# A change to a kernel

A Trainium2 kernel in Tile for eight cores. Each change is traced through the code before it is run; then its result is given, and at the end why.

## The inputs

From the reference program:

~~~python
kernel_name = 'mk_seq_postln_d1_jaxref_r4_1cc643'
_drawn_inputs = setup_float32
def setup_float32(seed: int=0):
    np.random.seed(seed)
    _w = jnp.asarray
    def _L0_attn_setup():
        import jax, jax.numpy as jnp
        import numpy as np
        B, T, C = (4, 512, 256)
        H = 16
        D = C // H
        key = jax.random.key(0)
        k1, k2, k3, k4, k5 = jax.random.split(key, 5)
        s = 0.02
        return {'x': jax.random.normal(k1, (B, T, C), dtype=jnp.float32), 'Wqkv': jax.random.normal(k2, (C, 3 * C), dtype=jnp.float32) * s, 'bqkv': jnp.zeros((3 * C,), dtype=jnp.float32), 'Wout': jax.random.normal(k3, (C, C), dtype=jnp.float32) * s, 'bout': jnp.zeros((C,), dtype=jnp.float32)}
    _L0_attn_in = _L0_attn_setup()
    def _L0_ffn_setup():
        import jax, jax.numpy as jnp
        import numpy as np
        D_IN, D_HID = (256, 1024)
        def _ternary(key, shape):
            return jax.random.randint(key, shape, -1, 2).astype(jnp.float32)
        def _tlin(x, w, s):
            return jnp.einsum('bsi,oi->bso', x, w) * s
        key = jax.random.key(0)
        ks = jax.random.split(key, 12)
        inv = lambda fan: 1.0 / np.sqrt(fan).astype(np.float32)
        return {'x': jax.random.normal(ks[0], (4, 512, D_IN), dtype=jnp.float32), 'w1_w': _ternary(ks[1], (D_HID, D_IN)), 'w1_s': jax.random.uniform(ks[2], (D_HID,), dtype=jnp.float32) * inv(D_IN), 'w2_w': _ternary(ks[3], (D_HID, D_IN)), 'w2_s': jax.random.uniform(ks[4], (D_HID,), dtype=jnp.float32) * inv(D_IN), 'h1_w': _ternary(ks[5], (D_HID, D_HID)), 'h1_s': jax.random.uniform(ks[6], (D_HID,), dtype=jnp.float32) * inv(D_HID), 'h2_w': _ternary(ks[7], (D_HID, D_HID)), 'h2_s': jax.random.uniform(ks[8], (D_HID,), dtype=jnp.float32) * inv(D_HID), 'w3_w': _ternary(ks[9], (D_IN, D_HID)), 'w3_s': jax.random.uniform(ks[10], (D_IN,), dtype=jnp.float32) * inv(D_HID)}
    _L0_ffn_in = _L0_ffn_setup()
    _d = {'L0_attn_x': _L0_attn_in['x'], 'L0_attn_Wqkv': _L0_attn_in['Wqkv'], 'L0_attn_bqkv': _L0_attn_in['bqkv'], 'L0_attn_Wout': _L0_attn_in['Wout'], 'L0_attn_bout': _L0_attn_in['bout'], 'L0_ffn_w1_w': _L0_ffn_in['w1_w'], 'L0_ffn_w1_s': _L0_ffn_in['w1_s'], 'L0_ffn_w2_w': _L0_ffn_in['w2_w'], 'L0_ffn_w2_s': _L0_ffn_in['w2_s'], 'L0_ffn_h1_w': _L0_ffn_in['h1_w'], 'L0_ffn_h1_s': _L0_ffn_in['h1_s'], 'L0_ffn_h2_w': _L0_ffn_in['h2_w'], 'L0_ffn_h2_s': _L0_ffn_in['h2_s'], 'L0_ffn_w3_w': _L0_ffn_in['w3_w'], 'L0_ffn_w3_s': _L0_ffn_in['w3_s']}
    _x0 = _d['L0_attn_x']
    _d['L0_attn_x'] = jax.random.normal(jax.random.fold_in(jax.random.key(0), 1), (16, 512, 256), dtype=_x0.dtype)
    del _x0
    return _d
def setup_float32(seed=0):
    import zlib
    import numpy as np
    out = dict(_drawn_inputs(seed))
    spreads = {'L0_attn_bqkv': (0.0, 0.1), 'L0_attn_bout': (0.0, 0.1)}
    factors = {'L0_attn_Wqkv': 4.786,
     'L0_ffn_w1_w': 8.0,
     'L0_ffn_w1_s': 8.0,
     'L0_ffn_w2_w': 8.0,
     'L0_ffn_w2_s': 8.0,
     'L0_ffn_h1_w': 8.0,
     'L0_ffn_h1_s': 8.0,
     'L0_ffn_h2_w': 8.0,
     'L0_ffn_h2_s': 8.0,
     'L0_ffn_w3_w': 8.0,
     'L0_ffn_w3_s': 8.0}
    for name, (base, spread) in spreads.items():
        noise = np.random.default_rng([zlib.crc32(name.encode()), seed]).standard_normal(out[name].shape)
        drawn = base * np.exp(spread * noise) if base else spread * noise
        out[name] = jnp.asarray(drawn.astype(out[name].dtype))
    for name, factor in factors.items():
        out[name] = (out[name] * factor).astype(out[name].dtype)
    return out
def setup_inputs():
    return {k: jnp.asarray(v).astype(jnp.bfloat16) for k, v in setup_float32(0).items()}
~~~

## The kernel

This version passes the check below.

~~~python
import concourse.tile as tile
from concourse import bass, masks, mybir
BF = mybir.dt.bfloat16
F32 = mybir.dt.float32
I32 = mybir.dt.int32
ACT = mybir.ActivationFunctionType
ALU = mybir.AluOpType
AX = mybir.AxisListType
GROUPS = [list(range(8))]
SAFE = (4.0 * 60.0) ** 2
def input_shard_spec():
    return {"L0_attn_x": (("core_a", "core_b", "hbm"), None, None)}
def run(*gens):
    gens = [g for g in gens if g is not None]
    while gens:
        for g in list(gens):
            try:
                next(g)
            except StopIteration:
                gens.remove(g)
def kernel(tc, ins, outs):
    nc = tc.nc
    out = outs[0]
    with (
        tc.sbuf_pool(name="const", bufs=1) as cp,
        tc.sbuf_pool(name="work", bufs=2) as wp,
        tc.psum_pool(name="ps_s", bufs=1) as ps_s,
        tc.psum_pool(name="ps_v", bufs=1) as ps_v,
        tc.psum_pool(name="ps_m", bufs=3) as ps_m,
    ):
        Kernel(nc, tc, ins, out, cp, wp, ps_s, ps_v, ps_m).build()
class Kernel:
    def __init__(self, nc, tc, ins, out, cp, wp, ps_s, ps_v, ps_m):
        self.nc, self.tc, self.ins, self.out = nc, tc, ins, out
        self.cp, self.wp, self.ps_s, self.ps_v, self.ps_m = cp, wp, ps_s, ps_v, ps_m
    def mm_bank(self, dtype=F32, cols=512):
        return self.ps_m.tile([128, cols], dtype, name="mm", tag="mm")
    def setup(self):
        nc, cp, ins = self.nc, self.cp, self.ins
        x = ins["L0_attn_x"].flatten_outer_dims() if hasattr(ins["L0_attn_x"], "flatten_outer_dims") else ins["L0_attn_x"][:, :, :].flatten_outer_dims()
        self.xT = cp.tile([128, 2, 1024], BF, name="xT")
        nc.sync.dma_start_transpose(self.xT[:], x)
        wqkv = cp.tile([128, 2, 768], BF, name="wqkv")
        nc.scalar.dma_start(out=wqkv[:], in_=ins["L0_attn_Wqkv"][:, :].rearrange("(k p) n -> p k n", p=128))
        rows = cp.tile([1, 32 * 32], BF, name="rows")
        nc.vector.memset(rows[:], 0.0)
        rv = rows[:].rearrange("o (h d) -> o h d", d=32)
        nc.vector.memset(rv[:, 16:32, 16:17], 1.0)
        b = ins["L0_attn_bqkv"]
        nc.scalar.dma_start(out=rv[:, :, 0:16], in_=b[0:512].rearrange("(o h d) -> o h d", o=1, d=16))
        bv = cp.tile([128, 256], BF, name="bv")
        nc.gpsimd.dma_start(out=bv[:], in_=b[512:768].partition_broadcast(128))
        self.bv = bv
        self.x_sb = cp.tile([128, 2, 4, 256], BF, name="x_sb")
        nc.scalar.dma_start(out=self.x_sb[:], in_=x.rearrange("(b t p) c -> p b t c", p=128, b=2))
        self.w1T = cp.tile([128, 2, 1024], BF, name="w1T")
        self.w2T = cp.tile([128, 2, 1024], BF, name="w2T")
        self.h1T = cp.tile([128, 8, 1024], BF, name="h1T")
        self.h2T = cp.tile([128, 8, 1024], BF, name="h2T")
        w3T = cp.tile([128, 8, 256], BF, name="w3T")
        for t, n in ((self.w1T, "w1_w"), (self.w2T, "w2_w"), (self.h1T, "h1_w"), (self.h2T, "h2_w"), (w3T, "w3_w")):
            nc.sync.dma_start_transpose(t[:], ins["L0_ffn_" + n][:, :])
        self.wout = cp.tile([128, 2, 256], BF, name="wout")
        nc.gpsimd.dma_start(out=self.wout[:], in_=ins["L0_attn_Wout"][:, :].rearrange("(k p) n -> p k n", p=128))
        bo = cp.tile([128, 256], BF, name="bo")
        nc.gpsimd.dma_start(out=bo[:], in_=ins["L0_attn_bout"][:].partition_broadcast(128))
        srow = cp.tile([32, 128], BF, name="srow")
        for i, n in enumerate(("w1_s", "w2_s", "h1_s", "h2_s")):
            nc.gpsimd.dma_start(out=srow[8 * i : 8 * i + 8, :], in_=ins["L0_ffn_" + n][:].rearrange("(m p) -> m p", p=128))
        s3 = cp.tile([128, 256], BF, name="s3")
        nc.gpsimd.dma_start(out=s3[:], in_=ins["L0_ffn_w3_s"][:].partition_broadcast(128))
        self.wqk = cp.tile([128, 2, 32, 32], BF, name="wqk")
        nc.vector.memset(self.wqk[:, 0, :, 16:32], 0.0)
        nc.vector.memset(self.wqk[:, 1, :, 16:32], 0.0)
        wv = wqkv[:].rearrange("p k (h d) -> p k h d", d=16)
        for k in range(2):
            nc.vector.tensor_copy(self.wqk[:, k, :, 0:16], wv[:, k, 0:32, :])
        self.wv = wqkv
        self.ident = cp.tile([128, 128], BF, name="ident")
        masks.make_identity(nc, self.ident[:])
        one = cp.tile([1, 1], BF, name="one")
        nc.vector.memset(one[:], 1.0)
        pb = self.mm_bank()
        for m in range(8):
            nc.tensor.matmul(pb[:, m : m + 1], lhsT=rows[:, m * 128 : m * 128 + 128], rhs=one[:], start=True, stop=True)
        self.bqk = cp.tile([128, 8], F32, name="bqk")
        nc.vector.tensor_copy(self.bqk[:], pb[:, 0:8])
        pt = self.mm_bank(BF, 1024)
        nc.tensor.transpose(pt[:, 0:32], srow[:], self.ident[0:32, 0:32])
        self.sc = cp.tile([128, 4, 8], F32, name="sc")
        nc.vector.tensor_copy(self.sc[:], pt[:, 0:32].rearrange("p (a m) -> p a m", a=4))
        self.half1 = cp.tile([128, 8], F32, name="half1")
        nc.vector.tensor_scalar(self.half1[:], self.sc[:, 0, :], 0.5, None, op0=ALU.mult)
        self.s12 = cp.tile([128, 8], F32, name="s12")
        nc.vector.tensor_tensor(self.s12[:], self.half1[:], self.sc[:, 1, :], op=ALU.mult)
        self.eps = cp.tile([128, 2], F32, name="eps")
        nc.gpsimd.memset(self.eps[:], -0.5)
        self.xb = cp.tile([128, 2, 4, 256], F32, name="xb")
        for bb in range(2):
            for t in range(4):
                nc.gpsimd.tensor_tensor(self.xb[:, bb, t, :], self.x_sb[:, bb, t, :], bo[:], op=ALU.add)
        self.w3s = cp.tile([128, 8, 256], BF, name="w3s")
        for k in range(8):
            nc.gpsimd.tensor_tensor(self.w3s[:, k, :], w3T[:, k, :], s3[:], op=ALU.mult)
        self.blk = cp.tile([128, 32], BF, name="blk")
        nc.gpsimd.memset(self.blk[:], 0.0)
        for j in range(4):
            nc.gpsimd.memset(self.blk[32 * j : 32 * j + 32, j : j + 1], 1.0)
        self.mx = cp.tile([128, 2, 4], F32, name="mx")
        self.qT = [cp.tile([128, 4, 2, 128], BF, name=f"qT{c}") for c in range(4)]
        self.kT = [cp.tile([128, 4, 2, 128], BF, name=f"kT{c}") for c in range(4)]
        self.vA = [[cp.tile([128, 16, 17], BF, name=f"vA{b}{c}") for c in range(4)] for b in range(2)]
        for b_ in range(2):
            for c in range(4):
                nc.gpsimd.memset(self.vA[b_][c][:, :, 16:17], 1.0)
        self.x1 = [cp.tile([128, 2, 256], BF, name=f"x1_{c}") for c in range(4)]
        self.x1T = [cp.tile([128, 2, 256], BF, name=f"x1T_{c}") for c in range(4)]
        self.every = [cp.tile([128, 8, 2, 256], BF, name=f"every{c}") for c in range(4)]
        self.oc = [cp.tile([128, 2, 256], BF, name=f"oc{c}") for c in range(4)]
    def qkv(self, c):
        nc = self.nc
        xv = self.xT[:].rearrange("p k (b t q) -> p k b t q", b=2, t=4)
        wq = self.wqk[:].rearrange("p k h d -> p k (h d)")
        for mp in range(4):
            ps = self.mm_bank()
            for i in range(2):
                m = 2 * mp + i
                for k in range(2):
                    nc.tensor.matmul(
                        ps[:, i * 256 : i * 256 + 256], lhsT=wq[:, k, m * 128 : m * 128 + 128], rhs=xv[:, k, :, c, :], start=k == 0, stop=k == 1
                    )
            for i in range(2):
                m = 2 * mp + i
                dst = (self.qT if m < 4 else self.kT)[c][:, m % 4, :, :]
                src = ps[:, i * 256 : i * 256 + 256].rearrange("p (b q) -> p b q", b=2)
                if i == 0:
                    nc.scalar.activation(dst, src, ACT.Identity, bias=self.bqk[:, m : m + 1])
                else:
                    nc.vector.tensor_scalar(dst, src, self.bqk[:, m : m + 1], None, op0=ALU.add)
        ps = self.mm_bank()
        for b in range(2):
            for k in range(2):
                nc.tensor.matmul(
                    ps[:, b * 256 : b * 256 + 256], lhsT=xv[:, k, b, c, :], rhs=self.wv[:, k, 512:768], start=k == 0, stop=k == 1
                )
        for b in range(2):
            nc.vector.tensor_tensor(
                self.vA[b][c][:, :, 0:16],
                ps[:, b * 256 : b * 256 + 256].rearrange("p (h d) -> p h d", d=16),
                self.bv[:].rearrange("p (h d) -> p h d", d=16),
                op=ALU.add,
            )
    def norms(self, c):
        nc = self.nc
        ps = self.mm_bank()
        for i, t in enumerate((self.qT, self.kT)):
            sq = self.wp.tile([128, 4, 256], BF, name="sq", tag="sq")
            flat = t[c][:].rearrange("p g b q -> p g (b q)")
            nc.vector.tensor_tensor(sq[:], flat, flat, op=ALU.mult)
            for g in range(4):
                nc.tensor.matmul(
                    ps[32 * g : 32 * g + 32, i * 256 : i * 256 + 256], lhsT=self.blk[:], rhs=sq[:, g, :], start=True, stop=True, tile_position=(0, 32 * g)
                )
        nc.vector.tensor_reduce(self.mx[:, :, c], ps[:].rearrange("p (i q) -> p i q", i=2), axis=AX.X, op=ALU.max)
    def check(self):
        nc, cp = self.nc, self.cp
        m2 = cp.tile([128, 2], F32, name="m2")
        nc.vector.tensor_reduce(m2[:], self.mx[:], axis=AX.X, op=ALU.max)
        pr = cp.tile([128, 1], F32, name="pr")
        nc.vector.tensor_tensor(pr[:], m2[:, 0:1], m2[:, 1:2], op=ALU.mult)
        ok = cp.tile([128, 1], BF, name="ok")
        nc.vector.tensor_scalar(ok[:], pr[:], SAFE, None, op0=ALU.is_le)
        ones = cp.tile([128, 1], BF, name="ones")
        nc.vector.memset(ones[:], 1.0)
        ps = self.mm_bank()
        nc.tensor.matmul(ps[0:1, 0:1], lhsT=ok[:], rhs=ones[:], start=True, stop=True)
        cnt = cp.tile([1, 1], I32, name="cnt")
        nc.vector.tensor_copy(cnt[:], ps[0:1, 0:1])
        return nc.values_load(cnt[0:1, 0:1], min_val=0, max_val=128)
    def true_max(self):
        nc, wp = self.nc, self.wp
        cm = wp.tile([128, 128], F32, name="cm", tag="cm", bufs=1)
        nc.gpsimd.memset(cm[:], 0.0)
        nc.gpsimd.affine_select(out=cm[:], in_=cm[:], pattern=[[-1, 128]], compare_op=ALU.is_ge, fill=-3.0e38, base=0, channel_multiplier=1)
        for t in range(4):
            for b in range(2):
                neg = wp.tile([128, 16], F32, name="neg", tag="neg")
                for h in range(16):
                    g, j = h // 4, h % 4
                    ps = self.mm_bank()
                    for kt in range(t + 1):
                        nc.tensor.matmul(
                            ps[:, kt * 128 : kt * 128 + 128],
                            lhsT=self.qT[t][32 * j : 32 * j + 32, g, b, :],
                            rhs=self.kT[kt][32 * j : 32 * j + 32, g, b, :],
                            start=True, stop=True, tile_position=(32 * j, 0),
                        )
                    s = wp.tile([128, 512], F32, name="s_row", tag="s_row", bufs=1)
                    if t:
                        nc.vector.tensor_copy(s[:, 0 : t * 128], ps[:, 0 : t * 128])
                    nc.vector.tensor_tensor(s[:, t * 128 : t * 128 + 128], ps[:, t * 128 : t * 128 + 128], cm[:], op=ALU.add)
                    nc.vector.tensor_reduce(neg[:, h : h + 1], s[:, 0 : t * 128 + 128], axis=AX.X, op=ALU.max, negate=True)
                wide = wp.tile([128, 4, 4, 32], BF, name="wide", tag="wide", bufs=1)
                nc.vector.memset(wide[:], 0.0)
                nc.vector.tensor_copy(wide[:, :, :, 16], neg[:].rearrange("p (g j) -> p g j", g=4))
                pt = self.mm_bank(BF, 1024)
                wf = wide[:].rearrange("p g j d -> p g (j d)")
                for g in range(4):
                    nc.tensor.transpose(pt[:, g * 128 : g * 128 + 128], wf[:, g, :], self.ident[:])
                nc.vector.tensor_tensor(
                    self.qT[t][:, :, b, :], self.qT[t][:, :, b, :], pt[:, 0:512].rearrange("p (g q) -> p g q", g=4), op=ALU.add
                )
    def attn(self, t):
        nc, wp = self.nc, self.wp
        yT = wp.tile([128, 2, 2, 128], BF, name="yT", tag="yT")
        for b in range(2):
            pT = []
            for kt in range(t + 1):
                p = wp.tile([128, 16, 128], BF, name="pT", tag="pT", bufs=8)
                pT.append(p)
                S = [self.ps_s.tile([128, 2, 512], F32, name=f"S{i}", tag=f"S{i}") for i in range(2)]
                for g in range(4):
                    for j in range(4):
                        nc.tensor.matmul(
                            S[j // 2][:, j % 2, g * 128 : g * 128 + 128],
                            lhsT=self.kT[kt][32 * j : 32 * j + 32, g, b, :],
                            rhs=self.qT[t][32 * j : 32 * j + 32, g, b, :],
                            start=True, stop=True, tile_position=(32 * j, 0),
                        )
                for i in range(2):
                    pv = p[:, 8 * i : 8 * i + 8, :]
                    nc.scalar.activation(pv.rearrange("p h q -> p (h q)"), S[i][:].rearrange("p j n -> p (j n)"), ACT.Exp, scale=0.25)
                    if kt == t:
                        nc.gpsimd.affine_select(out=pv, in_=pv, pattern=[[0, 8], [1, 128]], compare_op=ALU.is_ge, fill=0.0, base=0, channel_multiplier=-1)
                    yield
            acc = self.ps_v.tile([128, 16, 17], F32, name="acc", tag="acc")
            for j in range(4):
                for g in range(4):
                    h = 4 * g + j
                    for kt in range(t + 1):
                        nc.tensor.matmul(acc[:, h, :], lhsT=pT[kt][:, 4 * j + g, :], rhs=self.vA[b][kt][:, h, :], start=kt == 0, stop=kt == t)
            rec = wp.tile([128, 16], F32, name="rec", tag="rec")
            nc.vector.reciprocal(rec[:], acc[:, :, 16])
            y = wp.tile([128, 16, 16], BF, name="y", tag="y")
            nc.vector.tensor_tensor(y[:], acc[:, :, 0:16], rec[:].unsqueeze(2).to_broadcast([128, 16, 16]), op=ALU.mult)
            pt = self.mm_bank(BF, 1024)
            yf = y[:].rearrange("p h d -> p (h d)")
            for k in range(2):
                nc.tensor.transpose(pt[:, k * 128 : k * 128 + 128], yf[:, k * 128 : k * 128 + 128], self.ident[:])
            nc.vector.tensor_copy(yT[:, :, b, :], pt[:, 0:256].rearrange("p (k q) -> p k q", k=2))
            yield
        po = self.mm_bank()
        for b in range(2):
            for k in range(2):
                nc.tensor.matmul(po[:, b * 256 : b * 256 + 256], lhsT=yT[:, k, b, :], rhs=self.wout[:, k, :], start=k == 0, stop=k == 1)
        self.layernorm(po, self.xb[:, :, t, :], self.x1[t])
        pt = self.mm_bank(BF, 1024)
        for b in range(2):
            for k in range(2):
                nc.tensor.transpose(pt[:, k * 256 + b * 128 : k * 256 + b * 128 + 128], self.x1[t][:, b, k * 128 : k * 128 + 128], self.ident[:])
        nc.vector.tensor_copy(self.x1T[t][:].rearrange("p k n -> p (k n)"), pt[:, 0:512])
        yield
    def layernorm(self, ps, res, dst):
        nc, wp = self.nc, self.wp
        z = wp.tile([128, 2, 256], F32, name="z", tag="z")
        st = wp.tile([128, 2, 6], F32, name="st", tag="st")
        ag = wp.tile([128, 2, 2], F32, name="ag", tag="ag")
        ve = wp.tile([128, 2], F32, name="ve", tag="ve")
        rs = wp.tile([128, 2], F32, name="rs", tag="rs")
        nc.vector.tensor_tensor(z[:], ps[:].rearrange("p (b n) -> p b n", b=2), res, op=ALU.add)
        for b in range(2):
            nc.vector.bn_stats(st[:, b, :], z[:, b, :])
            nc.vector.bn_aggr(ag[:, b, :], st[:, b, :])
        nc.gpsimd.tensor_scalar(ve[:], ag[:, :, 1], 1e-5, None, op0=ALU.add)
        nc.gpsimd.tensor_tensor(rs[:], ve[:], self.eps[:], op=ALU.pow)
        for b in range(2):
            nc.vector.tensor_scalar(dst[:, b, :], z[:, b, :], ag[:, b, 0:1], rs[:, b : b + 1], op0=ALU.subtract, op1=ALU.mult)
    def ffn1(self, c):
        nc, wp = self.nc, self.wp
        self.h0 = wp.tile([128, 8, 256], BF, name="h0", tag="h0", bufs=1)
        for m in range(8):
            ps = self.mm_bank()
            for i, w in enumerate((self.w1T, self.w2T)):
                for k in range(2):
                    nc.tensor.matmul(ps[:, i * 256 : i * 256 + 256], lhsT=w[:, k, m * 128 : m * 128 + 128], rhs=self.x1T[c][:, k, :], start=k == 0, stop=k == 1)
            th = wp.tile([128, 256], F32, name="th", tag="th")
            nc.scalar.activation(th[:], ps[:, 0:256], ACT.Tanh, scale=self.half1[:, m : m + 1])
            a = wp.tile([128, 256], F32, name="a", tag="a")
            nc.vector.scalar_tensor_tensor(a[:], th[:], 1.0, ps[:, 0:256], op0=ALU.add, op1=ALU.mult)
            nc.vector.scalar_tensor_tensor(self.h0[:, m, :], ps[:, 256:512], self.s12[:, m : m + 1], a[:], op0=ALU.mult, op1=ALU.mult)
            yield
    def hidden(self, src, w, si):
        nc, wp = self.nc, self.wp
        dst = wp.tile([128, 8, 256], BF, name="hh", tag=f"hh{si}", bufs=1)
        for mp in range(4):
            ps = self.mm_bank()
            for i in range(2):
                m = 2 * mp + i
                for k in range(8):
                    nc.tensor.matmul(ps[:, i * 256 : i * 256 + 256], lhsT=w[:, k, m * 128 : m * 128 + 128], rhs=src[:, k, :], start=k == 0, stop=k == 7)
            for i in range(2):
                m = 2 * mp + i
                nc.scalar.activation(dst[:, m, :], ps[:, i * 256 : i * 256 + 256], ACT.Gelu, scale=self.sc[:, si, m : m + 1])
        return dst
    def gelus(self, c):
        self.hg = self.hidden(self.hidden(self.h0, self.h1T, 2), self.h2T, 3)
    def last(self, c):
        nc = self.nc
        hg = self.hg
        ps = self.mm_bank()
        for b in range(2):
            for k in range(8):
                nc.tensor.matmul(ps[:, b * 256 : b * 256 + 256], lhsT=hg[:, k, b * 128 : b * 128 + 128], rhs=self.w3s[:, k, :], start=k == 0, stop=k == 7)
        self.layernorm(ps, self.x1[c][:], self.oc[c])
        ev = self.every[c]
        cc = self.cc
        inc = cc.remote_dma_broadcast_einops(ev[:], self.oc[c][:], remote_sem=cc.sems[c], repeat="R p b f -> S p R b f")
        cc.wait_inc(cc.sems[c], inc, acquire=[ev[:]])
        nc.sync.dma_start(
            out=self.out.rearrange("r (t p) f -> t p r f", p=128)[c],
            in_=ev[:].rearrange("p r b f -> p (r b) f"),
        )
    def build(self):
        nc, tc = self.nc, self.tc
        self.setup()
        for c in range(4):
            self.qkv(c)
            self.norms(c)
        safe = self.check()
        with tc.If(safe < 128):
            self.true_max()
        with tc.manual_schedule(engines={mybir.EngineType.Activation}):
            run(self.attn(0))
            run(self.ffn1(0), self.attn(1))
            with tc.collective(replica_groups=GROUPS, shared_outs=[e[:] for e in self.every], sems=4) as cc:
                self.cc = cc
                for c in range(4):
                    self.gelus(c)
                    self.last(c)
                    if c < 3:
                        run(self.ffn1(c + 1), self.attn(c + 2) if c < 2 else None)
~~~

## The check

Each version is built for the chip and then run in the instruction-level simulator with its race detector on. The run must end, and the outputs must be finite and agree with the reference within bounds. A version can fail by a data race, a semaphore race, a deadlock, NaN or inf, wrong values, a read of memory that it has not written, or a refusal by the build. The simulator fills memory that was never written with NaN and refuses most reads of bytes that still belong to an earlier tile. Tile gives a tile its slot at its first write; tiles of one tag take their slots in the order in which the code first writes them, while other ready work may be reordered; a deadlock over slots is found when the kernel is built.

## Change 1, to the kernel above

~~~diff
--- before.py
+++ after.py
@@ -62,10 +62,13 @@
             nc.sync.dma_start_transpose(t[:], ins["L0_ffn_" + n][:, :])
         self.wout = cp.tile([128, 2, 256], BF, name="wout")
         nc.gpsimd.dma_start(out=self.wout[:], in_=ins["L0_attn_Wout"][:, :].rearrange("(k p) n -> p k n", p=128))
-        bo = cp.tile([128, 256], BF, name="bo")
-        nc.gpsimd.dma_start(out=bo[:], in_=ins["L0_attn_bout"][:].partition_broadcast(128))
-        srow = cp.tile([32, 128], BF, name="srow")
-        for i, n in enumerate(("w1_s", "w2_s", "h1_s", "h2_s")):
+        self.bo = cp.tile([1, 256], BF, name="bo")
+        nc.gpsimd.dma_start(out=self.bo[:], in_=ins["L0_attn_bout"][:].rearrange("(o n) -> o n", o=1))
+        s12 = cp.tile([128, 2, 1024], BF, name="s12")
+        nc.gpsimd.dma_start(out=s12[:, 0, :], in_=ins["L0_ffn_w1_s"][:].partition_broadcast(128))
+        nc.gpsimd.dma_start(out=s12[:, 1, :], in_=ins["L0_ffn_w2_s"][:].partition_broadcast(128))
+        srow = cp.tile([16, 128], BF, name="srow")
+        for i, n in enumerate(("h1_s", "h2_s")):
             nc.gpsimd.dma_start(out=srow[8 * i : 8 * i + 8, :], in_=ins["L0_ffn_" + n][:].rearrange("(m p) -> m p", p=128))
         s3 = cp.tile([128, 256], BF, name="s3")
         nc.gpsimd.dma_start(out=s3[:], in_=ins["L0_ffn_w3_s"][:].partition_broadcast(128))
@@ -86,27 +89,20 @@
         self.bqk = cp.tile([128, 8], F32, name="bqk")
         nc.vector.tensor_copy(self.bqk[:], pb[:, 0:8])
         pt = self.mm_bank(BF, 1024)
-        nc.tensor.transpose(pt[:, 0:32], srow[:], self.ident[0:32, 0:32])
-        self.sc = cp.tile([128, 4, 8], F32, name="sc")
-        nc.vector.tensor_copy(self.sc[:], pt[:, 0:32].rearrange("p (a m) -> p a m", a=4))
-        self.half1 = cp.tile([128, 8], F32, name="half1")
-        nc.vector.tensor_scalar(self.half1[:], self.sc[:, 0, :], 0.5, None, op0=ALU.mult)
-        self.s12 = cp.tile([128, 8], F32, name="s12")
-        nc.vector.tensor_tensor(self.s12[:], self.half1[:], self.sc[:, 1, :], op=ALU.mult)
+        nc.tensor.transpose(pt[:, 0:16], srow[:], self.ident[0:16, 0:16])
+        self.sc = cp.tile([128, 2, 8], F32, name="sc")
+        nc.vector.tensor_copy(self.sc[:], pt[:, 0:16].rearrange("p (a m) -> p a m", a=2))
         self.eps = cp.tile([128, 2], F32, name="eps")
         nc.gpsimd.memset(self.eps[:], -0.5)
-        self.xb = cp.tile([128, 2, 4, 256], F32, name="xb")
-        for bb in range(2):
-            for t in range(4):
-                nc.gpsimd.tensor_tensor(self.xb[:, bb, t, :], self.x_sb[:, bb, t, :], bo[:], op=ALU.add)
+        self.ones_row = cp.tile([1, 128], BF, name="ones_row")
+        nc.vector.memset(self.ones_row[:], 1.0)
+        self.s12, self.s3, self.w3T = s12, s3, w3T
         self.w3s = cp.tile([128, 8, 256], BF, name="w3s")
-        for k in range(8):
-            nc.gpsimd.tensor_tensor(self.w3s[:, k, :], w3T[:, k, :], s3[:], op=ALU.mult)
-        self.blk = cp.tile([128, 32], BF, name="blk")
+        self.blk = cp.tile([128, 4], BF, name="blk")
         nc.gpsimd.memset(self.blk[:], 0.0)
         for j in range(4):
             nc.gpsimd.memset(self.blk[32 * j : 32 * j + 32, j : j + 1], 1.0)
-        self.mx = cp.tile([128, 2, 4], F32, name="mx")
+        self.nrm = cp.tile([128, 4, 64], F32, name="nrm")
         self.qT = [cp.tile([128, 4, 2, 128], BF, name=f"qT{c}") for c in range(4)]
         self.kT = [cp.tile([128, 4, 2, 128], BF, name=f"kT{c}") for c in range(4)]
         self.vA = [[cp.tile([128, 16, 17], BF, name=f"vA{b}{c}") for c in range(4)] for b in range(2)]
@@ -117,6 +113,15 @@
         self.x1T = [cp.tile([128, 2, 256], BF, name=f"x1T_{c}") for c in range(4)]
         self.every = [cp.tile([128, 8, 2, 256], BF, name=f"every{c}") for c in range(4)]
         self.oc = [cp.tile([128, 2, 256], BF, name=f"oc{c}") for c in range(4)]
+    def scale_up(self):
+        nc = self.nc
+        for i, w in enumerate((self.w1T, self.w2T)):
+            for k in range(2):
+                nc.vector.tensor_tensor(w[:, k, :], w[:, k, :], self.s12[:, i, :], op=ALU.mult)
+    def scale_down(self):
+        nc = self.nc
+        for k in range(8):
+            nc.gpsimd.tensor_tensor(self.w3s[:, k, :], self.w3T[:, k, :], self.s3[:], op=ALU.mult)
     def qkv(self, c):
         nc = self.nc
         xv = self.xT[:].rearrange("p k (b t q) -> p k b t q", b=2, t=4)
@@ -129,14 +134,13 @@
                     nc.tensor.matmul(
                         ps[:, i * 256 : i * 256 + 256], lhsT=wq[:, k, m * 128 : m * 128 + 128], rhs=xv[:, k, :, c, :], start=k == 0, stop=k == 1
                     )
-            for i in range(2):
-                m = 2 * mp + i
-                dst = (self.qT if m < 4 else self.kT)[c][:, m % 4, :, :]
-                src = ps[:, i * 256 : i * 256 + 256].rearrange("p (b q) -> p b q", b=2)
-                if i == 0:
-                    nc.scalar.activation(dst, src, ACT.Identity, bias=self.bqk[:, m : m + 1])
-                else:
-                    nc.vector.tensor_scalar(dst, src, self.bqk[:, m : m + 1], None, op0=ALU.add)
+            dst = (self.qT if mp < 2 else self.kT)[c][:, 2 * (mp % 2) : 2 * (mp % 2) + 2, :, :].rearrange("p g b q -> p g (b q)")
+            src = ps[:].rearrange("p (g n) -> p g n", g=2)
+            if mp % 2 == 0 and c < 3:
+                for i in range(2):
+                    nc.scalar.activation(dst[:, i, :], src[:, i, :], ACT.Identity, bias=self.bqk[:, 2 * mp + i : 2 * mp + i + 1])
+            else:
+                nc.vector.tensor_tensor(dst, src, self.bqk[:, 2 * mp : 2 * mp + 2].unsqueeze(2).to_broadcast([128, 2, 256]), op=ALU.add)
         ps = self.mm_bank()
         for b in range(2):
             for k in range(2):
@@ -154,29 +158,35 @@
         nc = self.nc
         ps = self.mm_bank()
         for i, t in enumerate((self.qT, self.kT)):
-            sq = self.wp.tile([128, 4, 256], BF, name="sq", tag="sq")
-            flat = t[c][:].rearrange("p g b q -> p g (b q)")
-            nc.vector.tensor_tensor(sq[:], flat, flat, op=ALU.mult)
+            sq = self.wp.tile([128, 4, 2, 128], BF, name="sq", tag=f"sq{i}", bufs=1)
+            (nc.vector if i == 0 else nc.gpsimd).tensor_tensor(sq[:], t[c][:], t[c][:], op=ALU.mult)
             for g in range(4):
-                nc.tensor.matmul(
-                    ps[32 * g : 32 * g + 32, i * 256 : i * 256 + 256], lhsT=self.blk[:], rhs=sq[:, g, :], start=True, stop=True, tile_position=(0, 32 * g)
-                )
-        nc.vector.tensor_reduce(self.mx[:, :, c], ps[:].rearrange("p (i q) -> p i q", i=2), axis=AX.X, op=ALU.max)
+                for b in range(2):
+                    o = b * 32 + i * 16 + 4 * g
+                    nc.tensor.matmul(ps[:, o : o + 4], lhsT=sq[:, g, b, :], rhs=self.blk[:], start=True, stop=True)
+        nc.vector.tensor_copy(self.nrm[:, c, :], ps[:, 0:64])
     def check(self):
         nc, cp = self.nc, self.cp
-        m2 = cp.tile([128, 2], F32, name="m2")
-        nc.vector.tensor_reduce(m2[:], self.mx[:], axis=AX.X, op=ALU.max)
-        pr = cp.tile([128, 1], F32, name="pr")
+        m1 = cp.tile([128, 32], F32, name="m1")
+        nc.vector.tensor_reduce(m1[:], self.nrm[:].rearrange("p c (b n) -> p n (c b)", b=2), axis=AX.X, op=ALU.max)
+        idf = cp.tile([128, 128], F32, name="idf")
+        nc.gpsimd.tensor_copy(idf[:], self.ident[:])
+        pt = self.mm_bank()
+        for i in range(2):
+            nc.tensor.transpose(pt[0:16, i * 128 : i * 128 + 128], m1[:, 16 * i : 16 * i + 16], idf[:])
+        m2 = cp.tile([16, 2], F32, name="m2")
+        nc.vector.tensor_reduce(m2[:], pt[0:16, 0:256].rearrange("p (i n) -> p i n", i=2), axis=AX.X, op=ALU.max)
+        pr = cp.tile([16, 1], F32, name="pr")
         nc.vector.tensor_tensor(pr[:], m2[:, 0:1], m2[:, 1:2], op=ALU.mult)
-        ok = cp.tile([128, 1], BF, name="ok")
+        ok = cp.tile([16, 1], BF, name="ok")
         nc.vector.tensor_scalar(ok[:], pr[:], SAFE, None, op0=ALU.is_le)
         ones = cp.tile([128, 1], BF, name="ones")
         nc.vector.memset(ones[:], 1.0)
         ps = self.mm_bank()
-        nc.tensor.matmul(ps[0:1, 0:1], lhsT=ok[:], rhs=ones[:], start=True, stop=True)
+        nc.tensor.matmul(ps[0:1, 0:1], lhsT=ok[:], rhs=ones[0:16, :], start=True, stop=True)
         cnt = cp.tile([1, 1], I32, name="cnt")
         nc.vector.tensor_copy(cnt[:], ps[0:1, 0:1])
-        return nc.values_load(cnt[0:1, 0:1], min_val=0, max_val=128)
+        return nc.values_load(cnt[0:1, 0:1], min_val=0, max_val=16)
     def true_max(self):
         nc, wp = self.nc, self.wp
         cm = wp.tile([128, 128], F32, name="cm", tag="cm", bufs=1)
@@ -218,18 +228,18 @@
             for kt in range(t + 1):
                 p = wp.tile([128, 16, 128], BF, name="pT", tag="pT", bufs=8)
                 pT.append(p)
-                S = [self.ps_s.tile([128, 2, 512], F32, name=f"S{i}", tag=f"S{i}") for i in range(2)]
-                for g in range(4):
-                    for j in range(4):
-                        nc.tensor.matmul(
-                            S[j // 2][:, j % 2, g * 128 : g * 128 + 128],
-                            lhsT=self.kT[kt][32 * j : 32 * j + 32, g, b, :],
-                            rhs=self.qT[t][32 * j : 32 * j + 32, g, b, :],
-                            start=True, stop=True, tile_position=(32 * j, 0),
-                        )
                 for i in range(2):
+                    S = self.ps_s.tile([128, 2, 512], F32, name=f"S{i}", tag=f"S{i}")
+                    for g in range(4):
+                        for j in (2 * i, 2 * i + 1):
+                            nc.tensor.matmul(
+                                S[:, j % 2, g * 128 : g * 128 + 128],
+                                lhsT=self.kT[kt][32 * j : 32 * j + 32, g, b, :],
+                                rhs=self.qT[t][32 * j : 32 * j + 32, g, b, :],
+                                start=True, stop=True, tile_position=(32 * j, 0),
+                            )
                     pv = p[:, 8 * i : 8 * i + 8, :]
-                    nc.scalar.activation(pv.rearrange("p h q -> p (h q)"), S[i][:].rearrange("p j n -> p (j n)"), ACT.Exp, scale=0.25)
+                    nc.scalar.activation(pv.rearrange("p h q -> p (h q)"), S[:].rearrange("p j n -> p (j n)"), ACT.Exp, scale=0.25)
                     if kt == t:
                         nc.gpsimd.affine_select(out=pv, in_=pv, pattern=[[0, 8], [1, 128]], compare_op=ALU.is_ge, fill=0.0, base=0, channel_multiplier=-1)
                     yield
@@ -252,8 +262,9 @@
         po = self.mm_bank()
         for b in range(2):
             for k in range(2):
-                nc.tensor.matmul(po[:, b * 256 : b * 256 + 256], lhsT=yT[:, k, b, :], rhs=self.wout[:, k, :], start=k == 0, stop=k == 1)
-        self.layernorm(po, self.xb[:, :, t, :], self.x1[t])
+                nc.tensor.matmul(po[:, b * 256 : b * 256 + 256], lhsT=yT[:, k, b, :], rhs=self.wout[:, k, :], start=k == 0, stop=False)
+            nc.tensor.matmul(po[:, b * 256 : b * 256 + 256], lhsT=self.ones_row[:], rhs=self.bo[:], start=False, stop=True)
+        self.layernorm(po, self.x_sb[:, :, t, :], self.x1[t])
         pt = self.mm_bank(BF, 1024)
         for b in range(2):
             for k in range(2):
@@ -278,16 +289,18 @@
     def ffn1(self, c):
         nc, wp = self.nc, self.wp
         self.h0 = wp.tile([128, 8, 256], BF, name="h0", tag="h0", bufs=1)
-        for m in range(8):
-            ps = self.mm_bank()
+        for mp in range(4):
+            ps = [self.mm_bank(), self.mm_bank()]
             for i, w in enumerate((self.w1T, self.w2T)):
-                for k in range(2):
-                    nc.tensor.matmul(ps[:, i * 256 : i * 256 + 256], lhsT=w[:, k, m * 128 : m * 128 + 128], rhs=self.x1T[c][:, k, :], start=k == 0, stop=k == 1)
-            th = wp.tile([128, 256], F32, name="th", tag="th")
-            nc.scalar.activation(th[:], ps[:, 0:256], ACT.Tanh, scale=self.half1[:, m : m + 1])
-            a = wp.tile([128, 256], F32, name="a", tag="a")
-            nc.vector.scalar_tensor_tensor(a[:], th[:], 1.0, ps[:, 0:256], op0=ALU.add, op1=ALU.mult)
-            nc.vector.scalar_tensor_tensor(self.h0[:, m, :], ps[:, 256:512], self.s12[:, m : m + 1], a[:], op0=ALU.mult, op1=ALU.mult)
+                for n in range(2):
+                    m = 2 * mp + n
+                    for k in range(2):
+                        nc.tensor.matmul(ps[i][:, n * 256 : n * 256 + 256], lhsT=w[:, k, m * 128 : m * 128 + 128], rhs=self.x1T[c][:, k, :], start=k == 0, stop=k == 1)
+            th = wp.tile([128, 512], F32, name="th", tag="th")
+            nc.scalar.activation(th[:], ps[0][:], ACT.Tanh, scale=0.5)
+            a = wp.tile([128, 512], F32, name="a", tag="a")
+            nc.vector.scalar_tensor_tensor(a[:], th[:], 1.0, ps[0][:], op0=ALU.add, op1=ALU.mult)
+            nc.vector.scalar_tensor_tensor(self.h0[:, 2 * mp : 2 * mp + 2, :].rearrange("p m n -> p (m n)"), ps[1][:], 0.5, a[:], op0=ALU.mult, op1=ALU.mult)
             yield
     def hidden(self, src, w, si):
         nc, wp = self.nc, self.wp
@@ -303,7 +316,7 @@
                 nc.scalar.activation(dst[:, m, :], ps[:, i * 256 : i * 256 + 256], ACT.Gelu, scale=self.sc[:, si, m : m + 1])
         return dst
     def gelus(self, c):
-        self.hg = self.hidden(self.hidden(self.h0, self.h1T, 2), self.h2T, 3)
+        self.hg = self.hidden(self.hidden(self.h0, self.h1T, 0), self.h2T, 1)
     def last(self, c):
         nc = self.nc
         hg = self.hg
@@ -322,15 +335,24 @@
         )
     def build(self):
         nc, tc = self.nc, self.tc
+        act = {mybir.EngineType.Activation}
         self.setup()
+        with tc.manual_schedule(engines=act):
+            self.qkv(0)
+            first = self.attn(0)
+            for c in range(1, 4):
+                next(first, None)
+                self.qkv(c)
+            run(first)
+        self.scale_up()
         for c in range(4):
-            self.qkv(c)
             self.norms(c)
         safe = self.check()
-        with tc.If(safe < 128):
+        with tc.If(safe < 16):
             self.true_max()
-        with tc.manual_schedule(engines={mybir.EngineType.Activation}):
             run(self.attn(0))
+        self.scale_down()
+        with tc.manual_schedule(engines=act):
             run(self.ffn1(0), self.attn(1))
             with tc.collective(replica_groups=GROUPS, shared_outs=[e[:] for e in self.every], sems=4) as cc:
                 self.cc = cc
~~~

### Trace

1. The diff, hunk by hunk.
 - Setup loads: `bo` becomes `[1,256]`; a new `s12` `[128,2,1024]` receives w1_s and w2_s broadcast; `srow` shrinks to 16 rows.
 - Setup compute: the transpose covers 16 columns and `sc` is `[128,2,8]`; `half1`, the old `s12` and `xb` go; `ones_row` is new; `blk` is `[128,4]`; `nrm` replaces `mx`.
 - `scale_up` and `scale_down` are new methods.
 - `qkv` evacuation works on pairs of m.
 - `norms` and `check` use per-head maxima.
 - `attn`: S tiles are made one at a time, and the out bias comes by matmul.
 - `ffn1`: two mm banks per trip.
 - `gelus`: indices 0 and 1.
 - `build`: attn(0) is interleaved with qkv and repeated inside the If.

2. Loads and names. `srow[8*i:8*i+8]` for i=0,1 fills rows 0..15. `transpose(pt[:,0:16], srow, ident[0:16,0:16])` writes columns 0..15 in BF, an even count starting at 0, so every pair is a whole word. `sc` takes a=2, m=8: index 0 is h1 and 1 is h2, and `gelus` passes 0 and 1. The tags become hh0 and hh1, still distinct. `self.s12, self.s3, self.w3T` are assigned in setup before use. No remaining line reads `half1`, `xb` or `mx`.

3. Does the in-place scaling put the factor on the right axis? `w1T[p,k,m]` is w1[m, 128k+p], and `s12[:, i, :]` is indexed by m on every partition. `w[:, k, :]` and `s12[:, i, :]` are both `[128,1024]`. Output equals in0 exactly, so no partial overlap arises. The weights are 0 or ±8, so the bf16 products are exact. Readers are the ffn1 matmuls, later in code, ordered by the tile's RAW tracking. Closed.

4. ffn1. Trip mp=0: ps[0] holds gate m=0,1 and ps[1] holds up m=0,1, each 512 fp32, one bank. tanh with 0.5 on g, then a=(th+1)*g, then 0.5*u*a: silu(g)*u, the same as before with the scales in the weights. The last trip mp=3 writes h0[:,6:8]. The second `scalar_tensor_tensor` has ps[1] in PSUM and `a` in SBUF, so one PSUM input. Each half's start clears bits only after the other half's sum is complete in issue order.

5. Can two simultaneous mm tiles deadlock three slots? Take slots 0 and 1 for a trip and slot 2 for attn's `pt`. The next trip's ps[0] needs slot 0, released by the tanh and the first DVE op, which precede it in code and need only ps[0]; ps[1] needs slot 1, released after the second DVE op. `po` and the layernorm transposes likewise depend on earlier code only. Activation order equals code order. No later instruction is needed to free a slot, so no cycle.

6. qkv evacuation. mp=0: `dst` is qT[c][:,0:2] as `[128,2,256]`, `src` is the bank as `[128,2,256]`. mp=1 gives qT[:,2:4], mp=2 kT[:,0:2], mp=3 kT[:,2:4]. Bias columns 2mp and 2mp+1 equal m. For c=3 all four go to VectorE with a broadcast `bqk`: one PSUM input and one SBUF. All four g of each tile are written before use.

7. norms. `lhsT=sq[:,g,b,:]` is `[128,128]` and `blk` has a 1 in column j on rows 32j..32j+31, so the output is `[128,4]` at o. First o=0; i=1,g=2,b=1 gives 32+16+8=56; the last is 60..63. All 64 columns are written, then copied to `nrm[:,c,:]`. The GpSimd square reads and writes SBUF only. K row 16 adds a constant 1, harmless to the bound.

8. check. Strides of `nrm`: c 64, b 32; (c b) merges because 64 = 2*32, so input `[128,32,8]` reduces to `[128,32]`. The fp32 transposes put `[16,128]` into columns 0..127 and 128..255, F32 in and out, with `idf` F32. m2 `[16,2]` reads partitions 0..15, which are written. The count has K=16 on both operands and reaches 16. The condition `safe < 16` matches. Is the branch taken? Wqkv has spread 0.02*4.786=0.096, so q entries have spread about 1.5 and a squared norm averages near 38; maxima of perhaps 120 give 14400, below 57600. Not taken, and the early unshifted Exp stays finite.

9. attn S tiles. S0 receives j=0 in its first bank and j=1 in its second; S1 j=2,3. Row tiles 0 and 32 never share a bank, which the Trainium skill's PSUM page requires for two concurrent row tiles. Later S0 tiles keep the same j to bank map. Each tile is fully written (g=0..3, two j) before Exp.

10. Bias matmul. `ones_row` `[1,128]` and `bo` `[1,256]` give `[128,256]`; start=False after k=0,1. Could the b=1 start clear b=0's bits before the bias adds? Code order finishes b=0's three matmuls first. The skill's TensorE page has MATMULs in program order. The residual `x_sb[:, :, t, :]` is `[128,2,256]`, the unbiased x.

11. build. qkv(0), then attn(0) up to its first yield: b=0, i=0 only, needing qT[0], kT[0]; vA[0] is read at the third resume, also from qkv(0). qkv(1..3) come between the first yields, then b=1 and x1[0]. Inside the If, attn(0) rewrites x1[0] and x1T[0]; its tiles reuse tags whose earlier holders come from code already passed. true_max writes qT after the first attn(0) read it: a WAR that Tile tracks. ffn1(0) reads x1T[0] after both. `scale_down` writes all eight k of w3s before `last`.

12. const: 141792 (largest: every 32768, h1T and h2T 16384 each, qT and kT 8192 each). work: pT 32768, h0 and hh 12288, th and a 8192, sq 4096, z 4096, the rest 7232, total 68672. Sum 210464, against 224-16=208 KiB, or 212992, by the skill's SBUF page. It fits with about 2.5 KiB left. PSUM: 4 + 1 + 3 = 8 banks, unchanged.

13. Weighing. No fault was followed to a failure. The riskiest new access is the bias accumulation in `po` beside a second group in the same bank; the line `start=False, stop=True` placed inside the b loop closes it. Second is the repeated attn(0) inside the If, closed by dependencies through x1T[0]. Third is the SBUF margin. A pass is expected.

Verdict before the run: it passes the check (chance of passing: 82 in 100).

### Result

The version passed the check.

## Why change 1 passed

A near version was refused by the build:

~~~text
ValueError: Not enough space for pool "work" with 71.0625 kb per partition, max_allocated=0 in MemoryType.SB. There was 69.375 kb per partition left
Pool allocated at kernel.py:34
~~~

From that version to this one:

~~~diff
--- before.py
+++ after.py
@@ -159,5 +159,5 @@
         ps = self.mm_bank()
         for i, t in enumerate((self.qT, self.kT)):
-            sq = self.wp.tile([128, 4, 2, 128], BF, name="sq", tag=f"sq{i}")
+            sq = self.wp.tile([128, 4, 2, 128], BF, name="sq", tag=f"sq{i}", bufs=1)
             (nc.vector if i == 0 else nc.gpsimd).tensor_tensor(sq[:], t[c][:], t[c][:], op=ALU.mult)
             for g in range(4):
~~~

The place nearest to breaking is SBUF space in the pool "work". `norms` now gives the two squares separate tags, `tag=f"sq{i}"`, in a pool opened with `bufs=2`. A `[128, 4, 2, 128]` BF tile takes 2048 bytes per partition, so two tags of two slots would take 8192 bytes. `bufs=1` holds them at 4096, the amount the single old tag "sq" took with two slots.

The near version lacks only that `bufs=1`. Its message gives 71.0625 kb wanted against 69.375 kb left, a shortfall of 1.6875 kb. Taking off 4096 bytes leaves 67.0625 kb, or 68672 bytes, which fits with 2.3125 kb to spare. The rule is the builder's, stated in the message: a pool must fit in what the earlier pools leave. The same change also doubles `th` and `a` to 512 F32 columns, adding 4096 bytes. The constants shrink on balance: `xb` with its 8192 bytes goes, while the new `s12`, `nrm`, `idf`, `ones_row` and `m1` take 6016.

The bias matmul in `po` is another new risk. It stays right because `start=False, stop=True` follows each half's own two matmuls inside the b loop.

On a chip. No chip run of this version is shown, and a pass in the simulator leaves that open.

The trace in hindsight. Step 12 decided it: its work total of 68672 bytes is exactly the 67.0625 kb that the message implies once `bufs=1` is applied.

One number there is off. "about 2.5 KiB left" came from 212992 − 210464 = 2528 bytes; the message gives 71040 − 68672 = 2368 bytes, 2.3125 KiB. The 160 bytes between the two are not explained by the printed code.

Step 13 put this margin only third, although it was the narrowest place. Step 8's maxima "of perhaps 120" are an estimate; the pass does not show which way the If went. The pass settles the step 5 slot question for the build, and the values of the bias sum in step 10 for the simulator.

To carry over. When a change splits one tile tag into several or widens tiles in a pool with little space left, multiply each tag's bytes by its own bufs and add up the whole pool against what the earlier pools leave.
